# A change to a kernel

A Trainium2 kernel in raw Bass. Each change is traced through the code before it is run; then its result is given, and at the end why.

## The inputs

From the reference program:

~~~python
kernel_name = 'mk_decoder_preln_d1_seqx_r2_2b562a'
~~~

The reference program's inputs, by name, type and shape:

~~~text
x: float32 [2, 2048, 512]
ctx_1024: float32 [2, 128, 512]
mask_SxS2_bk0: bool [2048, 128]
L0_attn_w_fc: float32 [512, 512]
L0_attn_w_proj: float32 [512, 512]
L0_attn_ln_g: float32 [512]
L0_attn_ln_b: float32 [512]
L0_xattn_Wq: float32 [512, 1024]
L0_xattn_Wk: float32 [512, 1024]
L0_xattn_Wv: float32 [512, 1024]
L0_xattn_Wo: float32 [1024, 512]
L0_ffn_gate_w: float32 [512, 32]
L0_ffn_shared_gate_w: float32 [512, 1024]
L0_ffn_shared_up_w: float32 [512, 1024]
L0_ffn_shared_down_w: float32 [1024, 512]
L0_ffn_routed_gate_w: float32 [32, 512, 1024]
L0_ffn_routed_up_w: float32 [32, 512, 1024]
L0_ffn_routed_down_w: float32 [32, 1024, 512]
~~~

## The kernel

This version passes the check below. Parts that the changes do not touch are left out, as marked.

~~~python
from contextlib import ExitStack
import concourse.bass as bass
from concourse import mybir
TOK, C, P = 4096, 512, 128
NB = 2
KC = C // P
TILES = TOK // P
GT = 4
GTOK = GT * P
GROUPS = TOK // GTOK
EPS = 1e-5
class Link:
    def __init__(self, eng, sem, base=0):
        self.eng, self.sem, self.base, self.n = eng, sem, base, 0
    def __call__(self, ins):
        self.n += 1
        ins.then_inc(self.sem, 1)
        self.eng.wait_ge(self.sem, self.base + self.n)
# ... lines 19 to 29 left out
def self_attention(nc, ident, stats, x, w_fc, w_proj, ln_g, ln_b, x1, mybir, bass, ExitStack):
# ... lines 31 to 33 left out
    S = C * C // P
    SC = S // P
    NPAIR = SC // 2
    POOL_LOW = (1, 4, 6)
    NPL = len(POOL_LOW)
    x_t = x.rearrange("(t p) c -> p t c", p=P)
    x1_t = x1.rearrange("(t p) c -> p t c", p=P)
    with ExitStack() as ctx:
        sb = lambda n, s, d=F32: ctx.enter_context(nc.sbuf_tensor("a_" + n, s, d))
        ps = lambda n, s: ctx.enter_context(nc.psum_tensor("a_" + n, s, F32))
        sem = lambda n: ctx.enter_context(nc.semaphore("a_" + n))
# ... lines 45 to 61 left out
        names = ("ident0 ident w_in gb_in stat_in0 stat_in1 stat own_dve own_pool kv_t kvH kvL x_in0 x_in1 prep affined based"
                 " xt qH qL score relu pH p lowD lowP pv oT ot o1 out0 out1").split()
        s = {n: sem(n) for n in names}
        def pools(k, c):
            return NPL * k + sum(1 for m in POOL_LOW if m <= c)
        def dves(k, c):
            return (NPAIR - NPL) * k + sum(1 for m in range(c + 1) if m not in POOL_LOW)
        def wait_low(eng, k, c):
            if c < 0:
                k, c = k - 1, c + NPAIR
            if c in POOL_LOW:
                eng.wait_ge(s["lowP"], pools(k, c))
            else:
                eng.wait_ge(s["lowD"], dves(k, c))
        def groups(eng, body):
            body(0, True, False)
            with eng.Fori(1, GROUPS - 1) as g:
                body(g, False, False)
            body(GROUPS - 1, False, True)
        block = ctx.enter_context(nc.Block())
# ... lines 82 to 122 left out
        def _(pool):
            nc.gpsimd.memset(ident[:, :], 0.0).then_inc(s["ident0"], 1)
            pool.wait_ge(s["ident0"], 1)
            nc.gpsimd.affine_select(out=ident[:, :], in_=ident[:, :], compare_op=ALU.not_equal, fill=1.0,
                                    base=0, pattern=[[-1, P]], channel_multiplier=1).then_inc(s["ident"], 1)
# ... lines 128 to 135 left out
            def low(k, c):
                pool.wait_ge(s["pH"], NPAIR * k + c + 1)
                pool.wait_ge(s["p"], NPAIR * k + c + 1)
                nc.gpsimd.tensor_tensor(pL[:, c % 4, :, :], p[:, c % 2, :, :], pH[:, c % 4, :, :].bitcast(F32),
                                        ALU.subtract).then_inc(s["lowP"], 1)
# ... lines 141 to 143 left out
            def body(g, first, last):
                for h in range(NH):
                    k = g * NH + h
                    low(k, 1)
                    if not last:
                        affine(k + GT, Link(pool, s["own_pool"], k))
                    low(k, 4)
# ... lines 151 to 154 left out
                    low(k, 6)
            groups(pool, body)
        @block.scalar
        def _(act):
            def high(out, in_, func=ACT.Copy):
                return nc.scalar.activation(out, in_, func)
            for n in range(2 * KC):
                act.wait_ge(s["kv_t"], n + 1)
                dst = (kH, vH)[n // KC]
                high(dst[:, (n % KC) * KC:(n % KC + 1) * KC, :], kv[n % 2].rearrange("p (a c) -> p a c", a=KC)).then_inc(s["kvH"], 1)
            def q_high(g, t, h):
                act.wait_ge(s["xt"], t + 1)
                high(qH[:, bass.ds(g % 2, 1), :, h * P:(h + 1) * P].rearrange("p o h c -> p (o h) c"),
# ... lines 168 to 170 left out
            def out_copy(k, h):
                act.wait_ge(s["pv"], NPAIR * (k + 1))
                act.wait_ge(s["ot"], k) if not (isinstance(k, int) and k == 0) else None
                high(oT[:, :], pO[h % 2][:, :]).then_inc(s["oT"], 1)
            def body(g, first, last):
                for h in range(NH):
                    k = g * NH + h
                    for c in range(NPAIR):
# ... lines 179 to 183 left out
                        high(r[:, c % 2, :, :], pS[c % 2][:, :, :], ACT.Relu).then_inc(s["relu"], 1)
# ... lines 185 to 187 left out
                        high(pH[:, c % 4, :, :], r[:, c % 2, :, :], ACT.Square).then_inc(s["pH"], 1)
# ... lines 189 to 195 left out
        def _(dve):
# ... lines 197 to 216 left out
            for n in range(2 * KC):
                dve.wait_ge(s["kvH"], n + 1)
                high, low = ((kH, kL), (vH, vL))[n // KC]
                m = slice((n % KC) * KC, (n % KC + 1) * KC)
                nc.vector.tensor_tensor(low[:, m, :], kv[n % 2].rearrange("p (a c) -> p a c", a=KC),
                                        high[:, m, :].bitcast(F32), ALU.subtract).then_inc(s["kvL"], 1)
# ... lines 223 to 258 left out
            def body(g, first, last):
                for h in range(NH):
                    k = g * NH + h
                    for c in range(NPAIR):
# ... lines 263 to 269 left out
                        if c not in POOL_LOW:
                            dve.wait_ge(s["pH"], n + 1)
                            dve.wait_ge(s["p"], n + 1)
                            nc.vector.tensor_tensor(pL[:, c % 4, :, :], p[:, c % 2, :, :],
                                                    pH[:, c % 4, :, :].bitcast(F32), ALU.subtract).then_inc(s["lowD"], 1)
# ... lines 275 to 290 left out
        def _(pe):
            pe.wait_ge(s["ident"], 1)
            pe.wait_ge(s["w_in"], 32)
            for n in range(2 * KC):
                if n >= 2:
                    pe.wait_ge(s["kvL"], n - 1)
                for cb in range(KC):
                    j = n % KC
                    src = wf[:, cb, j * P:(j + 1) * P] if n < KC else wp[:, j, cb * P:(cb + 1) * P]
                    t = nc.tensor.transpose(kv[n % 2][:, cb * P:(cb + 1) * P], src, ident[:, :])
                t.then_inc(s["kv_t"], 1)
            def x_transpose(t, first):
# ... lines 303 to 305 left out
                for h in range(NH):
                    m = nc.tensor.transpose(pX[:, h, :], qn[:, h * P:(h + 1) * P], ident[:, :])
# ... lines 308 to 320 left out
            def out_transpose(k, first):
# ... lines 322 to 324 left out
                for t in range(GT):
                    m = nc.tensor.transpose(pT[:, t, :], oT[:, t * P:(t + 1) * P], ident[:, :])
                m.then_inc(s["ot"], 1)
            def body(g, first, last):
                pe.wait_ge(s["qL"], GT * g + GT)
                for h in range(NH):
                    k = g * NH + h
                    for c in range(NPAIR):
# ... lines 333 to 336 left out
                        for i in range(2):
                            m = 2 * c + i
                            at = (bass.ds(g % 2, 1), h, slice(None))
                            last_m = split_matmuls(nc, pS[c % 2][:, i, :], (kH[:, m, :], kL[:, m, :]),
                                                   tuple(q[(slice(None), *at)].rearrange("p o c -> p (o c)") for q in (qH, qL)),
# ... lines 342 to 357 left out
def wait(eng, sem, value):
    if not (isinstance(value, int) and value <= 0):
        eng.wait_ge(sem, value)
def split_weights(nc, ctx, tag, parts, mybir):
    F32 = mybir.dt.float32
    SLOTS = 3
    stage = ctx.enter_context(nc.sbuf_tensor(tag + "stage", [128, SLOTS, 1024], F32))
    arrived = [ctx.enter_context(nc.semaphore(f"{tag}w_in{i}")) for i in range(SLOTS)]
    high_done = ctx.enter_context(nc.semaphore(tag + "w_high"))
    low_done = ctx.enter_context(nc.semaphore(tag + "w_low"))
# ... lines 368 to 374 left out
    def high(act, start=0, stop=len(parts)):
        for n in range(start, stop):
            src, hi, _ = parts[n]
            act.wait_ge(arrived[n % SLOTS], 16 * (n // SLOTS + 1))
            nc.scalar.activation(hi, shaped(stage[:, n % SLOTS, :], hi), mybir.ActivationFunctionType.Copy).then_inc(high_done, 1)
    def low(dve, start=0, stop=len(parts)):
        for n in range(start, stop):
            src, hi, lo = parts[n]
            dve.wait_ge(high_done, n + 1)
            nc.vector.tensor_tensor(lo, shaped(stage[:, n % SLOTS, :], lo), hi.bitcast(F32),
                                    mybir.AluOpType.subtract).then_inc(low_done, 1)
    return load, high, low, low_done
# ... lines 387 to 394 left out
def cross_attention(nc, ident, stats, x1, ctx_in, mask, Wq, Wk, Wv, Wo, x2, mybir, bass, ExitStack):
# ... lines 396 to 409 left out
    with ExitStack() as keep:
        sbk = lambda n, s, d=F32: keep.enter_context(nc.sbuf_tensor("b_" + n, s, d))
# ... lines 412 to 416 left out
        with ExitStack() as ctx:
            sb = lambda n, s, d=F32: ctx.enter_context(nc.sbuf_tensor("b_" + n, s, d))
            ps = lambda n, s: ctx.enter_context(nc.psum_tensor("b_" + n, s, F32))
# ... lines 420 to 427 left out
            s = {n: ctx.enter_context(nc.semaphore("bs_" + n)) for n in
                 "c_in zero ct cH cL k_ps kH kL k_out0 k_out1 v_ps vH vL".split()}
# ... lines 430 to 435 left out
            load, high, low, low_done = split_weights(nc, ctx, "bs_", parts, mybir)
            block = ctx.enter_context(nc.Block())
# ... lines 438 to 454 left out
            def _(act):
                copy = lambda out, in_: nc.scalar.activation(out, in_, ACT.Copy)
                for i in range(2):
                    act.wait_ge(s["ct"], i + 1)
                    copy(cH[:, 2 * i:2 * i + 2, :, :], pC[i][:, :, :, :]).then_inc(s["cH"], 1)
                high(act, 0, KC)
                act.wait_ge(s["zero"], 2)
                for j in range(NPAIR):
                    high(act, KC + j // 2, KC + (j + 1) // 2)
                    act.wait_ge(s["k_ps"], j + 1)
                    for i in range(2):
                        row = slice(i * HD, (i + 1) * HD)
                        copy(kH[row, j, i, :], pK[j % 2][row, 0, :])
                    wait(act, s[f"k_out{j % 2}"], 32 * (j // 2))
                    copy(k1[0][:, j % 2, :], pK[j % 2][:, 1, :]).then_inc(s["kH"], 1)
                act.wait_ge(s["zero"], 4)
                for n in range(2 * NB):
                    high(act, 2 * KC + 2 * n, 2 * KC + 2 * n + 2)
                    act.wait_ge(s["v_ps"], n + 1)
                    b, half = divmod(n, 2)
                    for i in range(2):
                        m = copy(vH[:, b, half * NPAIR // 2:(half + 1) * NPAIR // 2, i, i * HD:(i + 1) * HD], pV[n % 2][:, :, i, :])
                    m.then_inc(s["vH"], 1)
            @block.vector
            def _(dve):
                sub = lambda out, in_, hi: nc.vector.tensor_tensor(out, in_, hi.bitcast(F32), ALU.subtract)
                for i in range(2):
                    dve.wait_ge(s["cH"], i + 1)
                    sub(cL[:, 2 * i:2 * i + 2, :, :], pC[i][:, :, :, :], cH[:, 2 * i:2 * i + 2, :, :]).then_inc(s["cL"], 1)
                low(dve, 0, KC)
                for j in range(NPAIR):
                    low(dve, KC + j // 2, KC + (j + 1) // 2)
                    dve.wait_ge(s["kH"], j + 1)
                    for i in range(2):
                        row = slice(i * HD, (i + 1) * HD)
                        sub(kL[row, j, i, :], pK[j % 2][row, 0, :], kH[row, j, i, :])
                    wait(dve, s[f"k_out{j % 2}"], 32 * (j // 2))
                    sub(k1[1][:, j % 2, :], pK[j % 2][:, 1, :], k1[0][:, j % 2, :]).then_inc(s["kL"], 1)
                dve.wait_ge(s["zero"], 4)
                for n in range(2 * NB):
                    low(dve, 2 * KC + 2 * n, 2 * KC + 2 * n + 2)
                    dve.wait_ge(s["vH"], n + 1)
                    b, half = divmod(n, 2)
                    for i in range(2):
                        at = (slice(None), b, slice(half * NPAIR // 2, (half + 1) * NPAIR // 2), i, slice(i * HD, (i + 1) * HD))
                        m = sub(vL[at], pV[n % 2][:, :, i, :], vH[at])
                    m.then_inc(s["vL"], 1)
            @block.tensor
            def _(pe):
                pe.wait_ge(s["c_in"], 16)
                for a in range(KC):
                    for b in range(NB):
                        m = nc.tensor.transpose(pC[a // 2][:, a % 2, b, :], cx[:, b, a * P:(a + 1) * P], ident[:, :])
# ... lines 508 to 526 left out
        with ExitStack() as ctx:
            sb = lambda n, s, d=F32: ctx.enter_context(nc.sbuf_tensor("b_" + n, s, d))
            ps = lambda n, s: ctx.enter_context(nc.psum_tensor("b_" + n, s, F32))
# ... lines 530 to 536 left out
            S = sb("S", [P, 2, SUB, KEYS])
# ... lines 538 to 544 left out
            s = {n: ctx.enter_context(nc.semaphore("b_" + n)) for n in
                 ("m_in own k_in x_in0 x_in1 r_in0 r_in1 bias normed xt xH xL q_ps qH qL score masked nmax exp rinv prob"
                  " tp tH tL pv aH aL wo res seen out0 out1").split()}
            def groups(eng, body):
                for b in range(NB):
                    body(b * BG, b, max(b - 1, 0), b == 0, False)
                    end = (b + 1) * BG - (b == NB - 1)
                    with eng.Fori(b * BG + 1, end) as g:
                        body(g, b, b, False, False)
                body(GROUPS - 1, NB - 1, NB - 1, False, True)
            block = ctx.enter_context(nc.Block())
# ... lines 556 to 655 left out
            def _(dve):
                sub = lambda out, in_, hi: nc.vector.tensor_tensor(out, in_, hi.bitcast(F32), ALU.subtract)
# ... lines 658 to 664 left out
                def x_low(t, i):
                    dve.wait_ge(s["xH"], t + 1)
                    at = (slice(None), slice(None), slice(i * P, (i + 1) * P))
                    sub(xL[at], pX[i % 2], xH[at]).then_inc(s["xL"], 1)
# ... lines 669 to 688 left out
                def t_low(m):
                    dve.wait_ge(s["tH"], m + 1)
                    sub(tL[:, :, :], pT[:, :, :], tH[:, :, :]).then_inc(s["tL"], 1)
                def a_low(m, j):
                    dve.wait_ge(s["aH"], m + 1)
                    sub(aL[:, j, :], pO[:, :], aH[:, j, :]).then_inc(s["aL"], 1)
# ... lines 695 to 713 left out
                for i in range(GT):
                    x_low(i, i)
# ... lines 716 to 718 left out
                def body(g, b, pb, first, last):
                    for j in range(NPAIR):
# ... lines 721 to 727 left out
                        if not last:
                            for i in {NPAIR - 2: (0, 1), NPAIR - 1: (2, 3)}.get(j, ()):
                                x_low(GT * g + GT + i, i)
# ... lines 731 to 749 left out
            def _(pe):
                def x_transpose(t, i, g):
# ... lines 752 to 756 left out
                    for a in range(KC):
                        m = nc.tensor.transpose(pX[i % 2][:, a, :], xn[:, i % 2, a * P:(a + 1) * P], ident[:, :])
# ... lines 759 to 772 left out
                def p_transpose(m, j):
                    pe.wait_ge(s["prob"], m + 1)
                    wait(pe, s["tL"], m)
                    for i in range(2):
                        for t in range(GT):
                            last = nc.tensor.transpose(pT[:, i, t * P:(t + 1) * P], S[:, j % 2, 2 * t + i, :], ident[:, :])
# ... lines 779 to 832 left out
def shared_experts(nc, ident, stats, x2, gate_w, Wg, Wu, Wd, onehot, xs, base_out, mybir, bass, ExitStack):
    F32, F32R = mybir.dt.float32, mybir.dt.float32r
    ALU, ACT, AX = mybir.AluOpType, mybir.ActivationFunctionType, mybir.AxisListType
    EXP = gate_w.shape[1]
    IC = Wg.shape[1] // P
    x2_t, xs_t, out_t = (a.rearrange("(t p) c -> p t c", p=P) for a in (x2, xs, base_out))
    with ExitStack() as ctx:
        sb = lambda n, s, d=F32: ctx.enter_context(nc.sbuf_tensor("c_" + n, s, d))
        ps = lambda n, s: ctx.enter_context(nc.psum_tensor("c_" + n, s, F32))
# ... lines 842 to 849 left out
        sg, h = sb("sg", [P, 2, GTOK]), sb("h", [P, 2, GTOK])
# ... lines 851 to 857 left out
        s = {n: ctx.enter_context(nc.semaphore("c_" + n)) for n in
             ("ramp g_in rH rL x_in0 x_in1 r_in0 r_in1 normed xt xH xL gate up sig gated h hH hL logit top own score xs xs_out"
              " down sum out0 out1").split()}
# ... lines 861 to 869 left out
        def groups(eng, body):
            body(0, True, False)
            with eng.Fori(1, GROUPS - 1) as g:
                body(g, False, False)
            body(GROUPS - 1, False, True)
        block = ctx.enter_context(nc.Block())
        row = lambda a, t: a[:, bass.ds(t, 1), :].rearrange("p o c -> p (o c)")
        @block.sync
        def _(sp):
# ... lines 879 to 888 left out
            def body(g, first, last):
                sp.wait_ge(s["xs"], g + 1)
                sp.dma_start(xs_t[:, bass.ds(g * GT, GT), :], xo[:, :, :]).then_inc(s["xs_out"], 16)
                for i in range(GT):
# ... lines 893 to 896 left out
                    wait(sp, s["sum"], t - 1)
# ... lines 898 to 901 left out
            def store(t, i):
                sp.wait_ge(s["sum"], t + 1)
# ... lines 904 to 912 left out
        def _(act):
# ... lines 914 to 922 left out
            def body(g, first, last):
                for i in range(IC):
# ... lines 925 to 927 left out
                    nc.scalar.activation(sg[:, i % 2, :], pG[i % 2][:, :], ACT.Sigmoid).then_inc(s["sig"], 1)
# ... lines 929 to 942 left out
        def _(dve):
            sub = lambda out, in_, hi: nc.vector.tensor_tensor(out, in_, hi.bitcast(F32), ALU.subtract)
# ... lines 945 to 950 left out
            def x_low(t, i):
                dve.wait_ge(s["xH"], t + 1)
                at = (slice(None), slice(None), slice(i * P, (i + 1) * P))
                sub(xL[at], pX[:, :, :], xH[at]).then_inc(s["xL"], 1)
# ... lines 955 to 983 left out
            for i in range(GT):
                x_low(i, i)
# ... lines 986 to 988 left out
            def body(g, first, last):
                for i in range(IC):
                    n = IC * g + i
                    dve.wait_ge(s["sig"], n + 1)
                    nc.vector.tensor_tensor(sg[:, i % 2, :], sg[:, i % 2, :], pG[i % 2][:, :], ALU.mult).then_inc(s["gated"], 1)
# ... lines 994 to 996 left out
                    nc.vector.tensor_tensor(h[:, i % 2, :], sg[:, i % 2, :], pU[i % 2][:, :], ALU.mult).then_inc(s["h"], 1)
# ... lines 998 to 1002 left out
                    sub(hL[:, i, :], h[:, i % 2, :], hH[:, i, :]).then_inc(s["hL"], 1)
# ... lines 1004 to 1008 left out
                for i in range(GT):
                    if not last:
                        x_low(GT * g + GT + i, i)
# ... lines 1012 to 1017 left out
                    nc.vector.tensor_tensor(o3[:, i % 2, :], pD[i % 2][:, :], xr[:, i % 2, :], ALU.add).then_inc(s["sum"], 1)
            groups(dve, body)
        @block.tensor
        def _(pe):
            def x_transpose(t, i):
                pe.wait_ge(s["normed"], t + 1)
                wait(pe, s["xL"], t)
                for a in range(KC):
                    m = nc.tensor.transpose(pX[:, a, :], x3[:, i, a * P:(a + 1) * P], ident[:, :])
                m.then_inc(s["xt"], 1)
            for i in range(GT):
                x_transpose(i, i)
            def hidden(out, wH, wL, i, count):
                for a in range(KC):
                    at = (slice(None), a, slice(i * P, (i + 1) * P))
                    m = split_matmuls(nc, out, (wH[at], wL[at]), (xH[:, a, :], xL[:, a, :]), a == 0, a == KC - 1)
                m.then_inc(count, 1)
            def logits(g):
                pe.wait_ge(s["own"], SL + RL * g)
                for t in range(GT):
                    for a in range(KC):
                        at = (slice(None), a, slice(t * P, (t + 1) * P))
                        m = split_matmuls(nc, pR[:, t, :], (xH[at], xL[at]), (rH[:, a, :], rL[:, a, :]), a == 0, a == KC - 1)
                m.then_inc(s["logit"], 1)
            def body(g, first, last):
                pe.wait_ge(s["xL"], GT * g + GT)
                if first:
                    pe.wait_ge(s["rL"], 1)
                    pe.wait_ge(low_done, KC)
                for i in range(IC):
                    n = IC * g + i
                    wait(pe, s["h"], n - 1)
                    hidden(pG[i % 2][:, :], wgH, wgL, i, s["gate"])
                    if first and i == 0:
                        pe.wait_ge(low_done, 2 * KC)
                    hidden(pU[i % 2][:, :], wuH, wuL, i, s["up"])
                    if i == 0:
                        logits(g)
                for i in range(GT):
                    t = GT * g + i
                    if not last:
                        x_transpose(t + GT, i)
                    if first and i == 0:
                        pe.wait_ge(low_done, len(parts))
                    wait(pe, s["sum"], t - 1)
                    for c in range(IC):
                        if i == 0:
                            pe.wait_ge(s["hL"], IC * g + c + 1)
                        at = (slice(None), c, slice(i * P, (i + 1) * P))
                        m = split_matmuls(nc, pD[i % 2][:, :], (hH[at], hL[at]), (wdH[:, c, :], wdL[:, c, :]), c == 0, c == IC - 1)
                    m.then_inc(s["down"], 1)
            groups(pe, body)
def routing_tables(nc, onehot, index, table, weights, mybir, ExitStack):
    F32, BF, I32 = mybir.dt.float32, mybir.dt.bfloat16, mybir.dt.int32
    ALU, AX = mybir.AluOpType, mybir.AxisListType
    EXP = onehot.shape[2]
    NSLOT, NIDX = table.shape[2], index.shape[1]
    with ExitStack() as ctx:
        sb = lambda n, s, d=F32: ctx.enter_context(nc.sbuf_tensor("r_" + n, s, d))
        ps = lambda n, s: ctx.enter_context(nc.psum_tensor("r_" + n, s, F32))
        tri, ones = sb("tri", [P, P], BF), sb("ones", [P, P], BF)
        rampi, lanei = sb("rampi", [P, P], I32), sb("lanei", [P, 1], I32)
        ramp, lane, thr = sb("ramp", [P, P]), sb("lane", [P, 1]), sb("thr", [P, EXP - 1])
        A, B = sb("A", [P, TILES, EXP]), sb("B", [P, TILES, EXP])
        cmp_n, cmp_s = sb("cmp_n", [P, EXP, EXP - 1]), sb("cmp_s", [P, NSLOT + 1, EXP])
        n_e, ea, eb, st128 = sb("n_e", [P, EXP]), sb("ea", [P, EXP]), sb("eb", [P, EXP]), sb("st128", [P, EXP])
        pos, posr, posq = sb("pos", [P, TILES]), sb("posr", [P, TILES]), sb("posq", [P, TILES])
        pi, pt = sb("pi", [P, TILES], I32), sb("pt", [P, TILES], I32)
        inrow, inslot = sb("inrow", [P, TILES, P], BF), sb("inslot", [P, TILES, 3, NIDX], BF)
        e_of, act_f, idx_f = sb("e_of", [P, NSLOT + 1]), sb("act_f", [P, NSLOT]), sb("idx_f", [P, NIDX])
        pR, pT = ps("pR", [P, 2, TILES // 2, EXP]), ps("pT", [P, 2, TILES // 2, EXP])
        pI = ps("pI", [P, 3, NIDX])
        s = {n: ctx.enter_context(nc.semaphore("r_" + n)) for n in "ones tri rampi own counted placed indexed".split()}
        block = ctx.enter_context(nc.Block())
        @block.sync
        def _(sp):
            for n in range(weights.pieces):
                weights.load(sp, 0, n)
        @block.scalar
        def _(act):
            for n in range(weights.pieces):
                weights.high(act, nc.scalar.copy, 0, n)
        @block.gpsimd
        def _(pool):
            nc.gpsimd.memset(ones[:, :], 1.0).then_inc(s["ones"], 1)
            nc.gpsimd.iota(rampi[:, :], pattern=[[1, P]], base=0, channel_multiplier=0).then_inc(s["rampi"], 1)
            nc.gpsimd.iota(lanei[:, :], pattern=[[0, 1]], base=0, channel_multiplier=1).then_inc(s["rampi"], 1)
# ... lines 1105 to 1112 stand in the diff
            half = TILES // 2
            for i in range(2):
                nc.tensor.matmul(pR[:, i, :, :], tri[:, :], onehot[:, i * half:(i + 1) * half, :], start=True, stop=True)
            for i in range(2):
                m = nc.tensor.matmul(pT[:, i, :, :], ones[:, :], onehot[:, i * half:(i + 1) * half, :], start=True, stop=True)
            m.then_inc(s["counted"], 1)
            pe.wait_ge(s["placed"], 1)
            for t in range(TILES):
                m = nc.tensor.matmul(pI[:, :, :], inrow[:, t, :], inslot[:, t, :, :], start=t == 0, stop=t == TILES - 1)
            m.then_inc(s["indexed"], 1)
        @block.vector
        def _(dve):
            v = nc.vector
            link = Link(dve, s["own"])
            flat = lambda a: a.rearrange("p i t e -> p (i t) e")
            dve.wait_ge(s["rampi"], 2)
            link(v.tensor_copy(ramp[:, :], rampi[:, :]))
            link(v.tensor_copy(lane[:, :], lanei[:, :]))
            link(v.tensor_scalar(thr[:, :], ramp[:, 1:EXP], float(P), None, ALU.mult))
            dve.wait_ge(s["counted"], 1)
            link(v.tensor_copy(A[:, :, :], flat(pT[:, :, :, :])))
            def running(a, b, n, axis_len):
                d = 1
                while d < axis_len:
                    v.tensor_copy(b[:, 0:d], a[:, 0:d])
                    link(v.tensor_tensor(b[:, d:], a[:, d:], a[:, 0:axis_len - d], ALU.add))
                    a, b, d = b, a, 2 * d
                return a
            incl = running(A, B, TILES, TILES)
            link(v.tensor_tensor(cmp_n[:, :, :], incl[:, TILES - 1, :].unsqueeze(2).to_broadcast([P, EXP, EXP - 1]),
                                 thr[:, :].unsqueeze(1).to_broadcast([P, EXP, EXP - 1]), ALU.is_gt))
            link(v.tensor_reduce(n_e[:, :], cmp_n[:, :, :], axis=AX.X, op=ALU.add))
            link(v.tensor_scalar(n_e[:, :], n_e[:, :], 1.0, None, ALU.add))
            link(v.tensor_copy(ea[:, :], n_e[:, :]))
            end = running(ea, eb, EXP, EXP)
            link(v.tensor_tensor(st128[:, :], end[:, :], n_e[:, :], ALU.subtract))
            link(v.tensor_scalar(st128[:, :], st128[:, :], float(P), None, ALU.mult))
            other = B if incl is A else A
            link(v.tensor_tensor(other[:, :, :], incl[:, :, :], flat(pT[:, :, :, :]), ALU.subtract))
            link(v.tensor_tensor(other[:, :, :], other[:, :, :], flat(pR[:, :, :, :]), ALU.add))
            link(v.tensor_tensor(other[:, :, :], other[:, :, :], st128[:, :].unsqueeze(1).to_broadcast([P, TILES, EXP]), ALU.add))
            link(v.tensor_tensor(other[:, :, :], other[:, :, :], onehot[:, :, :], ALU.mult))
            link(v.tensor_reduce(pos[:, :], other[:, :, :], axis=AX.X, op=ALU.add))
            link(v.tensor_copy(pi[:, :], pos[:, :]))
            link(v.tensor_single_scalar(pt[:, :], pi[:, :], P - 1, op=ALU.bitwise_and))
            link(v.tensor_copy(posr[:, :], pt[:, :]))
            link(v.tensor_single_scalar(pi[:, :], pi[:, :], P.bit_length() - 1, op=ALU.logical_shift_right))
            link(v.tensor_copy(posq[:, :], pi[:, :]))
            link(v.tensor_tensor(inrow[:, :, :], posr[:, :].unsqueeze(2).to_broadcast([P, TILES, P]),
                                 ramp[:, :].unsqueeze(1).to_broadcast([P, TILES, P]), ALU.is_equal))
            link(v.tensor_tensor(inslot[:, :, 0, :], posq[:, :].unsqueeze(2).to_broadcast([P, TILES, NIDX]),
                                 ramp[:, 0:NIDX].unsqueeze(1).to_broadcast([P, TILES, NIDX]), ALU.is_equal))
            link(v.tensor_scalar(inslot[:, :, 1, :], inslot[:, :, 0, :], lane[:, 0:1], None, ALU.mult))
            link(v.tensor_tensor(inslot[:, :, 2, :], inslot[:, :, 0, :], ramp[:, 0:TILES].unsqueeze(2).to_broadcast([P, TILES, NIDX]), ALU.mult))
            v.tensor_copy(idx_f[:, :], ramp[:, 0:NIDX]).then_inc(s["placed"], 1)
            link(v.tensor_tensor(cmp_s[:, :, :], ramp[:, 0:NSLOT + 1].unsqueeze(2).to_broadcast([P, NSLOT + 1, EXP]),
                                 end[:, :].unsqueeze(1).to_broadcast([P, NSLOT + 1, EXP]), ALU.is_ge))
            link(v.tensor_reduce(e_of[:, :], cmp_s[:, :, :], axis=AX.X, op=ALU.add))
            link(v.tensor_copy(table[:, 1, :], e_of[0:1, 0:NSLOT]))
            link(v.tensor_copy(table[:, 2, :], end[0:1, EXP - 1:EXP].to_broadcast([1, NSLOT])))
            link(v.tensor_tensor(act_f[:, :], e_of[:, 1:NSLOT + 1], e_of[:, 0:NSLOT], ALU.subtract))
            link(v.scalar_tensor_tensor(out=act_f[:, :], in0=e_of[:, 0:NSLOT], scalar=float(EXP - 1), in1=act_f[:, :],
                                        op0=ALU.is_lt, op1=ALU.mult))
            link(v.scalar_tensor_tensor(out=act_f[:, :], in0=e_of[:, 0:NSLOT], scalar=float(EXP), in1=act_f[:, :],
                                        op0=ALU.is_lt, op1=ALU.add))
            link(v.tensor_copy(table[:, 0, :], act_f[0:1, :]))
            dve.wait_ge(s["indexed"], 1)
            link(v.tensor_scalar(idx_f[:, :], pI[:, 0, :], -float(TOK), float(TOK), ALU.mult, ALU.add))
            link(v.tensor_tensor(idx_f[:, :], idx_f[:, :], pI[:, 1, :], ALU.add))
            link(v.scalar_tensor_tensor(out=idx_f[:, :], in0=pI[:, 2, :], scalar=float(P), in1=idx_f[:, :], op0=ALU.mult, op1=ALU.add))
            link(v.tensor_copy(index[:, :], idx_f[:, :]))
class ExpertWeights:
    def __init__(self, nc, ctx, Wg, Wu, Wd, mybir, bass):
        F32, F32R = mybir.dt.float32, mybir.dt.float32r
        self.nc, self.Wg, self.Wu, self.Wd, self.bass, self.F32, self.sub = nc, Wg, Wu, Wd, bass, F32, mybir.AluOpType.subtract
# ... lines 1188 to 1210 stand in the diff
        one = lambda w: w[self.bass.ds(e, 1), :, :].rearrange("o (a p) n -> (o a) p n", p=P)
        if n < self.gate_up:
            a, columns = n % KC, slice(n // KC * self.half, (n // KC + 1) * self.half)
            for i, w in enumerate((self.Wg, self.Wu)):
                sp.dma_start(self.raw[:, n, i, :], one(w)[a, :, columns]).then_inc(self.arrived[n], 16)
        else:
            a = 2 * (n - self.gate_up)
# ... lines 1218 to 1229 stand in the diff
    EXP, _, IW = weights.Wg.shape
    IC = IW // P
    HALF = weights.half
# ... lines 1233 to 1240 stand in the diff
    with ExitStack() as ctx:
        sb = lambda n, s, d=F32: ctx.enter_context(nc.sbuf_tensor("d_" + n, s, d))
        ps = lambda n, s: ctx.enter_context(nc.psum_tensor("d_" + n, s, F32))
# ... lines 1244 to 1249 stand in the diff
        pU = [ps(f"pU{i}", [P, HALF]) for i in range(2)]
        pT = [ps(f"pT{i}", [P, IC // 2, P]) for i in range(2)]
        pX, pD = ps("pX", [P, KC, P]), ps("pD", [P, C])
        names = ("zero ix ib iw x_in b_in turn xt xH xL silu h ht hH hL used sum").split()
        s = {n: ctx.enter_context(nc.semaphore("d_" + n)) for n in names}
        def slots(eng, body):
            look = lambda i, t, top: eng.value_load(table[0:1, i, bass.ds(t, 1)], min_val=0, max_val=top)
            with eng.Fori(0, table.shape[2] // BLOCK) as b:
                with eng.If(look(0, b * BLOCK, 2) > 0):
                    with eng.Fori(0, BLOCK) as i:
                        t = b * BLOCK + i
                        kind = look(0, t, 2)
                        with eng.If(kind == 1):
                            body(t, look(1, t, EXP), False)
                        with eng.If(kind == 2):
                            body(t, look(1, t, EXP), True)
        def after(t, n):
            return PIECES * t + len(AHEAD) + (0 if n in AHEAD else ORDER.index(n) + 1)
        block = ctx.enter_context(nc.Block())
        @block.sync
        def _(sp):
            with sp.Fori(1, EXP) as e:
                for n in range(PIECES):
                    wait_low(sp, e - 1, n)
                    weights.load(sp, e, n)
        @block.gpsimd
        def _(pool):
            indirect = bass.IndirectOffsetOnAxis
            bound = pool.to_reg(TOK - 1)
            for a in (xg, bg):
                nc.gpsimd.memset(a[:, :], 0.0).then_inc(s["zero"], 1)
            pool.wait_ge(s["zero"], 2)
            def indirect_dma(count, **how):
                pool.indirect_dma_start(bounds_check=bound, oob_is_err=False, **how).then_inc(count, 16)
            def gather_x(t, copied, count, arrived):
                nc.gpsimd.tensor_copy(ix[:, :], index[:, bass.ds(t, 1)]).then_inc(copied, 1)
                pool.wait_ge(s["zero"], 2)
                pool.wait_ge(copied, count)
                indirect_dma(arrived, out=xg[:, :], out_offset=None, in_=xs, in_offset=indirect(ap=ix[:, 0:1], axis=0))
            def gather_base(t):
                nc.gpsimd.tensor_copy(ib[:, :], index[:, bass.ds(t, 1)]).then_inc(s["ib"], 1)
                pool.wait_ge(s["zero"], 2)
                pool.wait_ge(s["ib"], t + 1)
                indirect_dma(s["b_in"], out=bg[:, :], out_offset=None, in_=base, in_offset=indirect(ap=ib[:, 0:1], axis=0))
            nc.gpsimd.memset(iw[:, :], 0).then_inc(s["iw"], 1)
            pool.wait_ge(s["iw"], 1)
            gather_x(0, s["zero"], 3, s["turn"])
            gather_base(0)
            pool.wait_ge(s["turn"], 16)
# ... lines 1299 to 1308 stand in the diff
                pool.wait_ge(s["turn"], 16 * t + 16)
                nc.gpsimd.tensor_copy(iw[:, :], index[:, bass.ds(t, 1)]).then_inc(s["iw"], 1)
                pool.wait_ge(s["zero"], 2)
                pool.wait_ge(s["iw"], t + 2)
                pool.wait_ge(s["sum"], t + 2)
                indirect_dma(s["turn"], out=out, out_offset=indirect(ap=iw[:, 0:1], axis=0), in_=og[:, :], in_offset=None)
                pool.wait_ge(s["b_in"], 16 * t + 16)
                gather_base(t + 1)
            slots(pool, body)
            used = pool.value_load(table[0:1, 2, 0:1], min_val=EXP, max_val=table.shape[2] - 1)
            pool.wait_ge(s["turn"], 16 * used + 16)
            pool.wait_ge(s["b_in"], 16 * used + 16)
            pool.wait_ge(s["x_in"], 16 * used + 16)
        @block.scalar
        def _(act):
            def x_high(t):
# ... lines 1325 to 1330 stand in the diff
                        if split:
                            act.wait_ge(s["used"], after(t, n))
                            weights.high(act, nc.scalar.copy, e + 1, n)
                def silu(n):
                    act.wait_ge(s["used"], after(t, KC * (n + 1) - 1))
                    nc.scalar.activation(sg[:, n, :], pG[n][:, :], ACT.Silu).then_inc(s["silu"], 1)
                def h_high(n):
                    act.wait_ge(s["ht"], 2 * t + n + 1)
# ... lines 1339 to 1352 stand in the diff
            sub = lambda out, in_, hi: nc.vector.tensor_tensor(out, in_, hi.bitcast(F32), ALU.subtract)
# ... lines 1354 to 1367 stand in the diff
                    dve.wait_ge(s["silu"], 2 * t + n + 1)
                    dve.wait_ge(s["h"], 2 * t + 2)
                    nc.vector.tensor_tensor(h[:, n, :], sg[:, n, :], pU[n][:, :], ALU.mult).then_inc(s["h"], 1)
# ... lines 1371 to 1386 stand in the diff
                dve.wait_ge(s["sum"], t + 1)
                nc.vector.tensor_tensor(og[:, :], pD[:, :], bg[:, :], ALU.add).then_inc(s["sum"], 1)
                low(10, 11)
            slots(dve, body)
        @block.tensor
        def _(pe):
            def x_transpose(arrived, count):
                pe.wait_ge(arrived, count)
                for a in range(KC):
                    m = nc.tensor.transpose(pX[:, a, :], xg[:, a * P:(a + 1) * P], ident[:, :])
                m.then_inc(s["xt"], 1)
            x_transpose(s["turn"], 16)
            def gate_up(e, half, chunks):
                for a in chunks:
                    n = half * KC + a
                    wait_low(pe, e, n)
                    for x, w, first, last in ((xH, wH, a == 0, False), (xH, wL, False, False), (xL, wH, False, a == KC - 1)):
                        for j, bank in enumerate((pG, pU)):
                            m = nc.tensor.matmul(bank[half][:, :], x[:, a, :], w[:, n, j, :], start=first, stop=last)
                    m.then_inc(s["used"], 1)
            pe.wait_ge(s["xL"], 1)
            pe.wait_ge(s["h"], 2)
            gate_up(0, 0, AHEAD)
            def body(t, e, split):
                def h_transpose(half):
                    pe.wait_ge(s["h"], 2 * t + 2 + half + 1)
                    for c in range(IC // 2):
                        m = nc.tensor.transpose(pT[half][:, c, :], h[:, half, c * P:(c + 1) * P], ident[:, :])
                    m.then_inc(s["ht"], 1)
                def down(n):
                    wait_low(pe, e, n)
                    pe.wait_ge(s["hL"], 2 * t + (n - GU) // (DN // 2) + 1)
                    for i in range(2):
                        c = 2 * (n - GU) + i
                        m = split_matmuls(nc, pD[:, :], (hH[:, c, :], hL[:, c, :]), (wH[:, n, i, :], wL[:, n, i, :]), c == 0, c == IC - 1)
                    m.then_inc(s["used"], 1)
                gate_up(e, 0, range(KC // 2, KC))
                gate_up(e, 1, range(KC - 1))
                h_transpose(0)
                gate_up(e, 1, (KC - 1,))
                x_transpose(s["x_in"], 16 * t + 16)
                pe.wait_ge(s["sum"], t + 1)
                down(GU)
                down(GU + 1)
                h_transpose(1)
                pe.wait_ge(s["xL"], t + 2)
                gate_up(e + 1 if split else e, 0, AHEAD)
                down(GU + 2)
                down(GU + 3)
            slots(pe, body)
def decoder_layer(nc, x, ctx_in, mask, w_fc, w_proj, ln_g, ln_b, Wq, Wk, Wv, Wo, gate_w, sg_w, su_w, sd_w, rg_w, ru_w, rd_w, out):
    F32 = mybir.dt.float32
    x1, x2, xs, base = (nc.dram_tensor(n, (TOK, C), F32, kind="Internal").ap() for n in ("x1", "x2", "xs", "base"))
    slots = 2 * (TOK // P)
    experts = gate_w.shape[1]
    with ExitStack() as ctx:
        ident = ctx.enter_context(nc.sbuf_tensor("ident", [P, P], F32))
        stats = ctx.enter_context(nc.sbuf_tensor("stats", [P, TILES, KC, 6], F32))
        self_attention(nc, ident, stats, x, w_fc, w_proj, ln_g, ln_b, x1, mybir, bass, ExitStack)
        cross_attention(nc, ident, stats, x1, ctx_in, mask, Wq, Wk, Wv, Wo, x2, mybir, bass, ExitStack)
        onehot = ctx.enter_context(nc.sbuf_tensor("onehot", [P, TILES, experts], mybir.dt.bfloat16))
        index = ctx.enter_context(nc.sbuf_tensor("index", [P, slots + 2], mybir.dt.int32))
        table = ctx.enter_context(nc.sbuf_tensor("table", [1, 3, slots], mybir.dt.int32))
        shared_experts(nc, ident, stats, x2, gate_w, sg_w, su_w, sd_w, onehot, xs, base, mybir, bass, ExitStack)
        weights = ExpertWeights(nc, ctx, rg_w, ru_w, rd_w, mybir, bass)
        routing_tables(nc, onehot, index, table, weights, mybir, ExitStack)
        routed_experts(nc, ident, xs, base, weights, index, table, out, mybir, bass, ExitStack)
_INS = ["x", "ctx_1024", "mask_SxS2_bk0", "L0_attn_w_fc", "L0_attn_w_proj", "L0_attn_ln_g", "L0_attn_ln_b",
        "L0_xattn_Wq", "L0_xattn_Wk", "L0_xattn_Wv", "L0_xattn_Wo", "L0_ffn_gate_w", "L0_ffn_shared_gate_w",
        "L0_ffn_shared_up_w", "L0_ffn_shared_down_w", "L0_ffn_routed_gate_w", "L0_ffn_routed_up_w", "L0_ffn_routed_down_w"]
def kernel(**inputs):
    import numpy as np
    import concourse.bacc as bacc
    from concourse.bass_utils import run_bass_kernel_spmd
    nc = bacc.Bacc("TRN2", target_bir_lowering=False, num_devices=1)
    arrays, args = {}, []
    for name in _INS:
        a = np.ascontiguousarray(inputs[name])
        if name == "x":
            a = a.reshape(TOK, C)
# ... lines 1467 to 1472 left out
~~~

## The check

Each version is built for the chip and then run in the instruction-level simulator with its race detector on. The run must end, and the outputs must be finite and agree with the reference within bounds. A version can fail by a data race, a semaphore race, a deadlock, NaN or inf, wrong values, a read of memory that it has not written, or a refusal by the build. The simulator fills memory that was never written with NaN and refuses most reads of bytes that still belong to an earlier tile. The race detector takes semaphore waits and drains, with what follows from them, as order. Queue order serves between TensorE's matmuls and transposes, except in the row-tile case below; on another engine it does not order a compute instruction's write after an earlier compute instruction's read, whatever the distance. It also counts as data races, when nothing orders them, two engines on one PSUM bank and 32-partition quadrant, reads included; two matmuls from different row tiles of one tiling mode into one bank and quadrant; and two Pool instructions in which different Q7 cores both read or both write the same 16 partitions, the cores being counted from each operand's start partition. A wait on an engine's compute instruction covers its earlier compute instructions. Most reads of SBUF or PSUM bytes last written under another tensor's name are refused, padding included.

## Change 1, to the kernel above

~~~diff
--- before.py
+++ after.py
@@ -1105,8 +1105,6 @@
             pool.wait_ge(s["ones"], 1)
             nc.gpsimd.affine_select(out=tri[:, :], in_=ones[:, :], compare_op=ALU.is_gt, fill=0.0,
                                     base=0, pattern=[[1, P]], channel_multiplier=-1).then_inc(s["tri"], 1)
-            for n in range(weights.pieces):
-                weights.low(pool, nc.gpsimd, 0, n)
         @block.tensor
         def _(pe):
             pe.wait_ge(s["tri"], 1)
@@ -1188,23 +1186,14 @@
         self.half = Wg.shape[2] // 2
         self.gate_up = 2 * KC
         self.pieces = self.gate_up + Wg.shape[2] // P // 2
-        self.pool_low = (3, 7)
-        self.dve_high = ()
         sb = lambda n, d: ctx.enter_context(nc.sbuf_tensor("e_" + n, [P, self.pieces, 2, self.half], d))
         self.raw, self.wH, self.wL = sb("raw", F32), sb("wH", F32R), sb("wL", F32R)
-        self.s = {n: ctx.enter_context(nc.semaphore("e_" + n)) for n in "highA highD lowD lowP".split()}
+        self.s = {n: ctx.enter_context(nc.semaphore("e_" + n)) for n in "high low".split()}
         self.arrived = [ctx.enter_context(nc.semaphore(f"e_w_in{n}")) for n in range(self.pieces)]
-    def _count(self, members, complement, e, n):
-        group = [m for m in range(self.pieces) if (m in members) != complement]
-        return len(group) * e + sum(1 for m in group if m <= n)
-    def high_count(self, n):
-        return self.s["highD" if n in self.dve_high else "highA"]
-    def low_count(self, n):
-        return self.s["lowP" if n in self.pool_low else "lowD"]
     def wait_high(self, eng, e, n):
-        eng.wait_ge(self.high_count(n), self._count(self.dve_high, n not in self.dve_high, e, n))
+        eng.wait_ge(self.s["high"], self.pieces * e + n + 1)
     def wait_low(self, eng, e, n):
-        eng.wait_ge(self.low_count(n), self._count(self.pool_low, n not in self.pool_low, e, n))
+        eng.wait_ge(self.s["low"], self.pieces * e + n + 1)
     def wait_raw(self, eng, e, n):
         eng.wait_ge(self.arrived[n], (32 if n < self.gate_up else 16) * (e + 1))
     def load(self, sp, e, n):
@@ -1218,12 +1207,12 @@
             sp.dma_start(self.raw[:, n, :, :], one(self.Wd)[a:a + 2, :, :].rearrange("a p n -> p a n")).then_inc(self.arrived[n], 16)
     def high(self, eng, copy, e, n):
         self.wait_raw(eng, e, n)
-        copy(self.wH[:, n, :, :], self.raw[:, n, :, :]).then_inc(self.high_count(n), 1)
+        copy(self.wH[:, n, :, :], self.raw[:, n, :, :]).then_inc(self.s["high"], 1)
     def low(self, eng, unit, e, n):
         self.wait_raw(eng, e, n)
         self.wait_high(eng, e, n)
         unit.tensor_tensor(self.wL[:, n, :, :], self.raw[:, n, :, :], self.wH[:, n, :, :].bitcast(self.F32),
-                           self.sub).then_inc(self.low_count(n), 1)
+                           self.sub).then_inc(self.s["low"], 1)
 def routed_experts(nc, ident, xs, base, weights, index, table, out, mybir, bass, ExitStack):
     F32, F32R, I32 = mybir.dt.float32, mybir.dt.float32r, mybir.dt.int32
     ALU, ACT = mybir.AluOpType, mybir.ActivationFunctionType
@@ -1233,8 +1222,6 @@
     BLOCK = 8
     GU, PIECES = weights.gate_up, weights.pieces
     DN = PIECES - GU
-    POOL_LOW = weights.pool_low
-    DVE_LOW = tuple(n for n in range(PIECES) if n not in POOL_LOW)
     AHEAD = (0, 1)
     ORDER = (2, 3, 4, 5, 6, 7, 8, 9, *AHEAD, 10, 11)
     wH, wL, wait_low = weights.wH, weights.wL, weights.wait_low
@@ -1244,6 +1231,7 @@
         xg, bg, og = sb("xg", [P, C]), sb("bg", [P, C]), sb("og", [P, C])
         ix, ib, iw = (sb(n, [P, 1], I32) for n in ("ix", "ib", "iw"))
         xH, xL = (sb(n, [P, KC, P], F32R) for n in ("xH", "xL"))
+        first = sb("first", [1, 1])
         sg, h = sb("sg", [P, 2, HALF]), sb("h", [P, 2, HALF])
         hH, hL = (sb(n, [P, IC, P], F32R) for n in ("hH", "hL"))
         pG = [ps(f"pG{i}", [P, HALF]) for i in range(2)]
@@ -1299,10 +1287,6 @@
             pool.wait_ge(s["xt"], 1)
             gather_x(1, s["ix"], 1, s["x_in"])
             def body(t, e, split):
-                if split:
-                    for n in POOL_LOW:
-                        pool.wait_ge(s["used"], after(t, n))
-                        weights.low(pool, nc.gpsimd, e + 1, n)
                 pool.wait_ge(s["x_in"], 16 * t + 16)
                 pool.wait_ge(s["xt"], t + 2)
                 gather_x(t + 2, s["ix"], t + 2, s["x_in"])
@@ -1325,6 +1309,7 @@
                 act.wait_ge(s["xt"], t + 1)
                 nc.scalar.copy(xH[:, :, :], pX[:, :, :]).then_inc(s["xH"], 1)
             x_high(0)
+            nc.scalar.activation(first[:, :], ident[0:1, 0:1], ACT.Silu)
             def body(t, e, split):
                 def high(*pieces):
                     for n in pieces:
@@ -1339,14 +1324,14 @@
                     nc.scalar.copy(hH[:, 4 * n:4 * n + 4, :], pT[n][:, :, :]).then_inc(s["hH"], 1)
                 high(0, 1)
                 silu(0)
-                high(2, 3, 4)
+                high(2)
                 h_high(0)
-                high(5)
+                high(3)
                 silu(1)
                 x_high(t + 1)
-                high(6, 7)
+                high(4, 5)
                 h_high(1)
-                high(8, 9, 10, 11)
+                high(6, 7, 8, 9, 10, 11)
             slots(act, body)
         @block.vector
         def _(dve):
@@ -1354,14 +1339,18 @@
             def x_low(t):
                 dve.wait_ge(s["xH"], t + 1)
                 sub(xL[:, :, :], pX[:, :, :], xH[:, :, :]).then_inc(s["xL"], 1)
-            x_low(0)
             for n in range(2):
                 nc.vector.memset(h[:, n, :], 0.0).then_inc(s["h"], 1)
             nc.vector.memset(og[:, :], 0.0).then_inc(s["sum"], 1)
+            for n in range(KC + 2):
+                weights.low(dve, nc.vector, 0, n)
+            x_low(0)
+            for n in range(KC + 2, PIECES):
+                weights.low(dve, nc.vector, 0, n)
             def body(t, e, split):
                 def low(*pieces):
                     for n in pieces:
-                        if split and n in DVE_LOW:
+                        if split:
                             dve.wait_ge(s["used"], after(t, n))
                             weights.low(dve, nc.vector, e + 1, n)
                 def gate(n):
@@ -1371,16 +1360,16 @@
                 def h_low(n):
                     dve.wait_ge(s["hH"], 2 * t + n + 1)
                     sub(hL[:, 4 * n:4 * n + 4, :], pT[n][:, :, :], hH[:, 4 * n:4 * n + 4, :]).then_inc(s["hL"], 1)
-                low(0)
+                low(0, 1)
                 gate(0)
-                low(1, 2, 4)
+                low(2)
                 h_low(0)
-                low(5)
+                low(3)
                 gate(1)
                 x_low(t + 1)
-                low(6)
+                low(4, 5)
                 h_low(1)
-                low(8, 9)
+                low(6, 7, 8, 9)
                 dve.wait_ge(s["used"], PIECES * (t + 1) + len(AHEAD))
                 dve.wait_ge(s["b_in"], 16 * t + 16)
                 dve.wait_ge(s["turn"], 16 * t + 16)
~~~

### Trace

1. Hunks in order.
- Routing block, Pool: the twelve `weights.low(pool, nc.gpsimd, 0, n)` calls go.
- `ExpertWeights`: `highA highD lowD lowP` become `high` and `low`. `wait_high` and `wait_low` wait for `pieces * e + n + 1`, and the increments follow the new names.
- `routed_experts`: `POOL_LOW` and `DVE_LOW` go.
- New SBUF tensor `first`, [1, 1].
- Pool body: the split lows and their `used` waits go.
- ACT: a `Silu` from `ident[0:1, 0:1]` into `first`, and a new order of `high` pieces.
- DVE prologue: memsets first, then lows 0..5, `x_low(0)`, lows 6..11.
- DVE body: all twelve pieces, in a new order.

2. Sizes. `h_high` uses `4 * n:4 * n + 4`, so IC = 8, IW = 1024 and HALF = 512. `gate_up` = 8 and `pieces` = 8 + 4 = 12. PSUM is pG 2, pU 2, pT 2, pX 1 and pD 1, eight banks, unchanged. SBUF grows by one tiny tensor. The three weight tensors take 147,456 bytes and the rest printed for this phase is about 32 KB, far below the roughly 208 KiB limit.

3. Does `n + 1` on one counter name the right piece? Strictly ascending production by one engine is enough for this. ACT in routing makes 0..11, so `high` = 12. ACT in the body makes 0,1 | 2 | 3 | 4,5 | 6..11, ascending. DVE prologue makes 0..5, then 6..11, so `low` = 12. DVE body makes 0,1 | 2 | 3 | 4,5 | 6,7,8,9 | 10,11, also ascending. For e+1 = 1, piece 5 leaves `low` = 18 = 12·1 + 5 + 1. For e+1 = 7, piece 11 would leave 96. Each semaphore has a single incrementing engine, so no other increment can meet a wait.

4. Who makes the e = 0 lows before PE reads them? The Pool producer is gone. DVE now waits for `arrived[n]` 32 or 16 and `high` n + 1, all already produced in routing, and writes `wL` under the same name. PE's `gate_up(0, 0, AHEAD)` waits for `low` 1 and 2. The SP load of e = 1 waits for `low` n + 1, so raw is overwritten only after DVE's read. That load's `arrived` increments also follow DVE's wait on the same semaphore.

5. Overwrites by e+1. `after(t, n)` gives 12t+2 for pieces 0,1; 12t+3 for 2; 12t+4 for 3; 12t+8 for 7; 12t+10 for 9; 12t+13 for 10; 12t+14 for 11. PE increments `used` in the order 2,3,4,5,6,7,8,9,0,1,10,11, which matches ORDER. For t = 0, piece 2, `used` >= 3 means PE finished piece 2 of e. PE had waited for `low` >= 3 before it, so ACT's overwrite of `wH[2]` also follows DVE's read in low(0, 2). DVE's overwrite of `wL` carries the same `used` wait.

6. Can the new interleaving deadlock? One split trip t:
- ACT high 0,1 needs `used` 12t+2, already met, and raw e+1. SP loads that after low(e, n), which an earlier trip or the prologue completed.
- DVE low 0,1 follows. PE runs pieces 2,3, then ACT `silu(0)` at 12t+4, and DVE `gate(0)` gives `h` 2t+3.
- PE does 4,5,6, needing only lows of e, then `h_transpose(0)`. ACT high 2 at 12t+3 and `h_high(0)` follow, and DVE low 2 and `h_low(0)` follow them.
- ACT high 3, then `silu(1)` at 12t+8. PE piece 7 needs nothing from `gate(1)`. DVE low 3 and `gate(1)` follow.
- PE `x_transpose` waits for `x_in`, ACT `x_high(t+1)` follows, and DVE `x_low(t+1)` gives `xL` t+2.
- PE down 8,9 needs `hL` 2t+1 and `sum` t+1, both met. Then `h_transpose(1)`.
- ACT high 4,5 and `h_high(1)`; DVE low 4,5 and `h_low(1)`.
- PE AHEAD for e+1 needs `low` 12(e+1)+2, met at the trip's start. Down 10,11 needs `hL` 2t+2, met.
- ACT high 6..9 at up to 12t+10 unblocks DVE low 6..9. DVE's wait for 12t+14 comes after all of DVE's contributions to PE.
- DVE low 10,11 closes the trip.
No cycle appears.

7. The next trip t+1 wants low(e+1, 2..9), all issued before the `sum` add, and 10,11 directly after it. A trip without split skips all pieces, and PE keeps e. At the last expert no split means no missing load. The chain is finite there too.

8. Prologue deadlock? PE waits for `xL` 1 and `h` 2. DVE raises `h` first, runs six lows needing only routing results, then `x_low(0)` needs `xH` 1 from ACT, needing `xt` 1 from PE, whose transpose waits only for Pool's `turn` 16. Pool then waits for `xt` 1. None of these needs `xL`, so it proceeds.

9. Waits removed with the Pool lows. Did Pool need `used` for anything else? `gather_x(t + 2)` is held by `x_in` 16t+16 (ix free) and `xt` t+2 (xg read). The scatter is held by `sum` t+2. `gather_base(t + 1)` comes after `sum` t+2, when DVE has read bg, and after `b_in` 16t+16. DVE's rewrite of og waits for `turn` 16t+16, which is the scatter of t−1. Nothing hung on the removed waits.

10. PSUM with the moved operations. The pX rewrite at trip t follows PE's earlier wait for `xL` t+1. pG[0] and pU[0], rewritten in AHEAD, follow `h` 2t+3, which covers `silu(0)` and `gate(0)`. pT[0] at t follows `hL` 2t−1 from the previous trip. pG[1] and pU[1] at t follow `h` 2t+2. ACT and DVE readings of pX and pT are chained by `xH` and `hH`. No bank is shared by two engines unordered.

11. `first`: ACT reads one element of `ident`, written long ago by Pool, from SBUF and writes its own fp32 tensor, which nobody reads. The name `first` in `gate_up` is that function's own loop variable. In the ACT function nothing rebinds it, so the closure resolves. The Trainium skill's "ScalarE: Activation LUTs" describes ACTIVATE as computing from loaded table sets, so an early Silu changes when the table is loaded.

12. DVE operands for the lows are SBUF tensors starting at partition 0, so the differing-quadrant hang of the skill's "VectorE: DVE Perf Modes" has no entry. No printed line still names `pool_low`, `DVE_LOW` or `_count`.

13. Weighing: the riskiest new access is DVE's write of `wL[:, n]` for e+1 under a single counter. `dve.wait_ge(s["used"], after(t, n))` with the ascending order closes it. No fault was found, and the forecast is that the run ends with correct values.

Verdict before the run: it passes the check (chance of passing: 95 in 100).

### Result

The version passed the check.

## Why change 1 passed

A near version failed with a data race:

~~~text
RaceCondition: Single-core race (core 0)
WRITE(d_sg) without proper synchronization with prior op WRITE(d_sg) which is Activation instruction #1565, but this WRITE is only synchronized with Activation instructions through #1564.
Prior Instruction I-12550 : ACT Activation out=[dt.float32@d_sg_set:[[1024, 1], [1, 1]]] in=[dt.float32@ident_set:[[128, 1], [1, 1]], 0, 1, 0] func=ActivationFunctionType.Silu 
Current Instruction I-12670 : ACT Activation wait:S[d_used]>=R[Activation_tmp_12667] out=[dt.float32@d_sg_set:[[1024, 128], [1, 512]]] in=[dt.float32@d_pG0_set:[[512, 128], [1, 512]], 0, 1, 0] func=ActivationFunctionType.Silu  update:S[d_silu]++1
~~~

From that version to this one:

~~~diff
--- before.py
+++ after.py
@@ -1232,4 +1232,5 @@
         ix, ib, iw = (sb(n, [P, 1], I32) for n in ("ix", "ib", "iw"))
         xH, xL = (sb(n, [P, KC, P], F32R) for n in ("xH", "xL"))
+        first = sb("first", [1, 1])
         sg, h = sb("sg", [P, 2, HALF]), sb("h", [P, 2, HALF])
         hH, hL = (sb(n, [P, IC, P], F32R) for n in ("hH", "hL"))
@@ -1309,5 +1310,5 @@
                 nc.scalar.copy(xH[:, :, :], pX[:, :, :]).then_inc(s["xH"], 1)
             x_high(0)
-            nc.scalar.activation(sg[0:1, 0, 0:1], ident[0:1, 0:1], ACT.Silu)
+            nc.scalar.activation(first[:, :], ident[0:1, 0:1], ACT.Silu)
             def body(t, e, split):
                 def high(*pieces):
~~~

The easiest place to break was the added early Silu. It carries no `then_inc`, so only a wait on a later ACT instruction or an explicit drain could cover it, and neither comes before `silu(0)` of the first trip. In the near version it wrote `sg[0:1, 0, 0:1]`, and `silu(0)` in the first trip writes `sg[:, 0, :]`.

The message names that pair. The current Activation waits on `d_used` and is ordered only through #1564, while the early Silu is #1565. #1564 is likely the `x_high(0)` copy: it raises `xH`, DVE's `x_low(0)` waits for that and raises `xL`, PE waits for `xL` 1 before the matmuls that raise `used`, and ACT waits on `used`.

The version here writes `first[:, :]` instead, a [1, 1] tensor no other printed line touches, so nothing needs ordering after it. The deciding rule comes from the message and the check above: a later ACT write to the same bytes needs a wait or an explicit drain that covers the earlier ACT write, and queue order did not serve.

The merged counters hold because `high` and `low` each have one incrementing engine running pieces 0 to 11 in ascending order. Each rewrite of `wH` and `wL` for e+1 waits for `after(t, n)`, which matches PE's order 2 to 9, 0, 1, 10, 11. The simulator pass says nothing about the chip.

The trace in hindsight. The forecast was right. Step 11 decided the added Silu: it "writes its own fp32 tensor, which nobody reads". The near message concerns a second write, so the fuller reason is that nobody else writes `first` either; the step left that unsaid. The last step ranked the `wL` rewrite as riskiest, closed by steps 3 and 5. Recounted, 12t+3 for piece 2, 12t+8 for piece 7, 12t+14 for piece 11 and `low` 18 after piece 5 of expert 1 agree with the code. The result settles, for the simulator, the deadlock questions of steps 6 and 8.

To carry over. When an activation is added only to bring a table in early and has no semaphore increment, check every later writer as well as every reader of its output, including those on the same engine. An output tensor of its own, written once and whose bytes nothing else touches later, leaves nothing to order after that write.
